# A change to a kernel

A Trainium2 kernel in Tile. Each change is traced through the code before it is run; then its result is given, and at the end why.

## The inputs

The reference program's inputs, by name, type and shape:

~~~text
x: float32 [32, 128, 128]
ctx_1024: float32 [32, 128, 128]
mask_1x1xSxS2_if1: int32 [1, 1, 128, 128]
L0_attn_w_qkv: float32 [384, 128]
L0_attn_w_out: float32 [128, 128]
L0_xattn_Wq: float32 [128, 128]
L0_xattn_bq: float32 [128]
L0_xattn_Wk: float32 [128, 128]
L0_xattn_bk: float32 [128]
L0_xattn_Wv: float32 [128, 128]
L0_xattn_bv: float32 [128]
L0_xattn_Wo: float32 [128, 128]
L0_xattn_bo: float32 [128]
L0_ffn_Wq: float32 [128, 128]
L0_ffn_Wk: float32 [128, 128]
L0_ffn_Wv: float32 [128, 128]
L0_ffn_Wo: float32 [128, 128]
L0_ffn_Wff: float32 [128, 128]
L1_attn_w_qkv: float32 [128, 384]
L1_xattn_Wq: float32 [128, 128]
L1_xattn_bq: float32 [128]
L1_xattn_Wk: float32 [128, 128]
L1_xattn_bk: float32 [128]
L1_xattn_Wv: float32 [128, 128]
L1_xattn_bv: float32 [128]
L1_xattn_Wo: float32 [128, 128]
L1_xattn_bo: float32 [128]
L1_ffn_W_up: float32 [64, 1024]
L1_ffn_A_up: float32 [64, 64, 32]
L1_ffn_B_up: float32 [64, 64, 32]
L1_ffn_scale_up: float32 [1]
L1_ffn_bias_up: float32 [4096]
L1_ffn_W_down: float32 [64, 4096]
L1_ffn_A_down: float32 [64, 32, 64]
L1_ffn_B_down: float32 [64, 32, 64]
L1_ffn_scale_down: float32 [1]
L1_ffn_bias_down: float32 [1024]
L2_attn_w_in: float32 [384, 128]
L2_attn_b_in: float32 [384]
L2_attn_conv_w: float32 [384, 3]
L2_attn_conv_b: float32 [384]
L2_attn_w1: float32 [64, 33]
L2_attn_b1: float32 [64]
L2_attn_w2: float32 [256, 64]
L2_attn_b2: float32 [256]
L2_attn_filt_bias: float32 [2, 128]
L2_attn_filt_decay: float32 [2, 128]
L2_attn_w_out: float32 [128, 128]
L2_attn_b_out: float32 [128]
L2_xattn_W_q: float32 [128, 128]
L2_xattn_b_q: float32 [128]
L2_xattn_W_k: float32 [128, 128]
L2_xattn_b_k: float32 [128]
L2_xattn_W_v: float32 [128, 128]
L2_xattn_b_v: float32 [128]
L2_xattn_W_out: float32 [128, 128]
L2_xattn_b_out: float32 [128]
L2_ffn_W1: float32 [512, 128]
L2_ffn_b1: float32 [512]
L2_ffn_W2: float32 [128, 512]
L2_ffn_b2: float32 [128]
L2_ffn_scale: float32 []
L3_attn_Wq: float32 [128, 1024]
L3_attn_Wk: float32 [128, 1024]
L3_attn_Wv: float32 [128, 1024]
L3_attn_W_pre_th: float32 [16, 16]
L3_attn_W_post_th: float32 [16, 16]
L3_attn_mem_k: float32 [16, 4, 64]
L3_attn_mem_v: float32 [16, 4, 64]
L3_attn_head_scale_params: float32 [1, 16, 1, 1]
L3_attn_Wg: float32 [128, 1024]
L3_attn_bg: float32 [1024]
L3_attn_Wo: float32 [1024, 128]
L3_xattn_wq: float32 [128, 128]
L3_xattn_bq: float32 [128]
L3_xattn_wk: float32 [128, 128]
L3_xattn_bk: float32 [128]
L3_xattn_wv: float32 [128, 128]
L3_xattn_bv: float32 [128]
L3_ffn_Wqkv: float32 [6, 128, 3072]
L3_ffn_q_scale: float32 [6, 64]
L3_ffn_k_scale: float32 [6, 64]
L3_ffn_Wo: float32 [6, 1024, 128]
L3_ffn_ln_g: float32 [6, 128]
L3_ffn_ln_b: float32 [6, 128]
L3_ffn_W1: float32 [6, 128, 682]
L3_ffn_b1: float32 [6, 682]
L3_ffn_W2: float32 [6, 341, 128]
L3_ffn_b2: float32 [6, 128]
~~~

## The kernel

This version passes the check below. Parts that the changes do not touch are left out, as marked.

~~~python
import math
from contextlib import ExitStack
import ml_dtypes
import numpy as np
import concourse.bacc as bacc
import concourse.bass as bass
import concourse.tile as tile
from concourse import mybir
from concourse.bass_utils import run_bass_kernel_spmd
from concourse.masks import make_identity
F32 = mybir.dt.float32
BF16 = mybir.dt.bfloat16
I32 = mybir.dt.int32
U32 = mybir.dt.uint32
# ... lines 15 to 17 left out
PSUM = bass.MemoryType.PSUM
DRAM = bass.MemoryType.DRAM
NB = 32
S = 128
D = 128
EPS = 1e-5
DEPTH = 6
# ... lines 25 to 83 left out
def _rows(i):
    out = {}
    for name, key in (("L0x_bv", "L0_xattn_bv"), ("L0x_bo", "L0_xattn_bo"), ("L1x_bv", "L1_xattn_bv"),
                      ("L1x_bo", "L1_xattn_bo"), ("L2a_bout", "L2_attn_b_out"), ("L2x_bv", "L2_xattn_b_v"),
                      ("L2x_bo", "L2_xattn_b_out"), ("L3x_bv", "L3_xattn_bv")):
        out[name] = np.asarray(i[key])
# ... lines 90 to 92 left out
def _constants():
    p = np.arange(128)
# ... lines 95 to 97 left out
    lin = (np.arange(128) / f(127)).astype(f)
    pe = np.sin((lin[:, None] * np.arange(33, dtype=f)[None, :] * f(10.0)).astype(f)).astype(f).T
    c["pe"] = np.stack([pe[:, ::-1], pe], axis=1)
    c["tw"] = np.broadcast_to(np.stack([lin[::-1], lin])[None], (128, 2, 128))
    small = [
        (p[:, None] % 32 // 8 == np.arange(4)),
        (p[:, None] // 32 == np.arange(4)),
        (p[:, None] // 64 == np.arange(2)),
        (p[:, None] % 32),
        (p[:, None] % 64),
        (p[:, None] // 4 == np.arange(32)),
        (p[:, None] // 2 == np.arange(64)),
        (p[:, None] % 8 == np.arange(8)),
        (p[:, None] == 2 * np.arange(8) + 1),
        (p[:, None] == np.arange(4)),
    ]
    c["small"] = np.concatenate([a.astype(f) for a in small], axis=1)
# ... lines 115 to 120 left out
    ], axis=1).astype(f)
    q, k = p[:, None], p[None, :]
    causal = np.where(k > q, f(-125.0), f(0.0))
    band = np.where((k > q) | (q > k + 32), f(-1.0e30), f(0.0))
    c["half"] = np.concatenate([np.tile(causal, (1, 4)), np.tile(band, (1, 4))], axis=1).astype(bf)
    a, ib, j = (p % 8)[:, None, None], np.arange(16)[None, :, None], np.arange(132)[None, None, :]
    c["mem"] = np.where(8 * ib + a < j - 4, f(FMASK), f(0.0)).reshape(128, 16 * 132)
    hide = np.full((128, 1360), -1.0e30, f)
    for ib in range(16):
        w = 32 * (ib // 4) + 36
        at = (0, 144, 416, 832)[ib // 4] + (ib % 4) * w
        hide[:, at:at + w] = np.where((8 * ib + p % 8)[:, None] < np.arange(w)[None] - 4, f(-1.0e30), f(0.0))
# ... lines 133 to 138 stand in the diff
    t = p.astype(f)
    fr = t[:, None] * inv[None, :]
    fr = np.concatenate([fr, fr], -1)
    base = ((half + f(0.4 * 64)) / f(1.4 * 64)).astype(f)
    power = (t - 64) / f(16)
    sc = np.power(base[None, :], power[:, None]).astype(f)
    sc = np.concatenate([sc, sc], -1)
    sgn = np.where(np.arange(64) < 32, f(-1), f(1))
    cos, sin = np.cos(fr).astype(f), (np.sin(fr) * sgn).astype(f)
    c["rot"] = np.stack([np.stack([cos * sc, sin * sc], 1), np.stack([cos / sc, sin / sc], 1)], 1).astype(f)
# ... lines 149 to 151 left out
for _n, _w in (("m4", 4), ("r4", 4), ("h2", 2), ("j32", 1), ("j64", 1), ("g32", 32), ("t64", 64), ("a8", 8),
# ... lines 153 to 155 left out
BIG = {n: j for j, n in enumerate(("anti", "shift", "bd", "lup", "ldn"))}
def _layout(i):
    mats, cols, rows = _mats(i), _cols(i), _rows(i)
    a = {
        "x": i["x"], "ctx": i["ctx_1024"],
        "mask": np.asarray(i["mask_1x1xSxS2_if1"]).reshape(128, 128),
        "mats": np.stack(list(mats.values()), axis=1),
        "cols": np.stack(list(cols.values()), axis=1),
        "rows": np.stack(list(rows.values()))[None],
    }
    wu = np.asarray(i["L1_ffn_W_up"]).reshape(64, 8, 128).transpose(2, 1, 0)
    a["wup"] = wu
    wd = np.asarray(i["L1_ffn_W_down"]).reshape(64, 64, 64).transpose(1, 2, 0)
    a["wdn"] = np.concatenate([wd, wd], axis=0)
    bu = np.asarray(i["L1_ffn_bias_up"]).reshape(64, 64)
    a["bup"] = np.concatenate([bu, bu], axis=0)
# ... lines 172 to 181 stand in the diff
    z = np.zeros((128, 4), b2.dtype)
    z[:, 0] = b2
    a["lb"] = np.stack([np.asarray(i["L2_ffn_b1"]), z.reshape(512)])
    a["aw"] = np.concatenate([np.asarray(i[f"L3_attn_W{n}"]) for n in "qkvg"], axis=1)
    a["awo"] = np.asarray(i["L3_attn_Wo"]).reshape(8, 128, 128).transpose(1, 0, 2)
    a["abg"] = np.asarray(i["L3_attn_bg"]).reshape(1, 1024)
    pre = np.repeat(np.asarray(i["L3_attn_W_pre_th"]).T, 8, axis=0)
    post = np.repeat(np.asarray(i["L3_attn_W_post_th"]).T, 8, axis=0)
    hs = np.broadcast_to(np.asarray(i["L3_attn_head_scale_params"]).reshape(1, 16), (128, 16))
    a["ath"] = np.concatenate([pre, post, hs], axis=1)
    a["abgT"] = np.asarray(i["L3_attn_bg"]).reshape(8, 128).T
    mv = np.asarray(i["L3_attn_mem_v"]).transpose(1, 0, 2).reshape(4, 1024)
    a["amvr"] = np.tile(np.concatenate([mv, np.zeros_like(mv)]), (16, 1))
    a["amk"] = np.asarray(i["L3_attn_mem_k"]).transpose(1, 0, 2).reshape(4, 1024)
    a["amv"] = np.asarray(i["L3_attn_mem_v"]).transpose(1, 0, 2).reshape(4, 1024)
    a["dqkv"] = i["L3_ffn_Wqkv"]
    a["dwo"] = np.asarray(i["L3_ffn_Wo"]).reshape(DEPTH, 8, 128, 128).transpose(0, 2, 1, 3)
# ... lines 199 to 201 left out
    w2 = np.concatenate([w2, np.asarray(i["L3_ffn_b2"])[:, None], np.zeros((DEPTH, 384 - 342, 128), w2.dtype)], axis=1)
    a["dw2"] = w2.reshape(DEPTH, 3, 128, 128).transpose(0, 2, 1, 3)
    qs = np.stack([np.asarray(i["L3_ffn_q_scale"]), np.asarray(i["L3_ffn_k_scale"])], axis=1)
    a["dqs"] = np.stack([qs, np.concatenate([qs[..., 32:], qs[..., :32]], -1)], axis=2).reshape(1, DEPTH * 256)
    a.update(_constants())
    return {n: np.ascontiguousarray(v) for n, v in a.items()}, list(mats), list(cols), list(rows)
class General:
    def __init__(self, ctx, tc, i, out, names):
# ... lines 210 to 212 left out
        self.mat_at = {n: j for j, n in enumerate(mats)}
        self.col_at = {n: j for j, n in enumerate(cols)}
        self.row_at = {n: j for j, n in enumerate(rows)}
        cp = self.cp = ctx.enter_context(tc.tile_pool(name="const", bufs=1))
        self.X = cp.tile([128, NB, 128], F32, name="X")
        self.load_x()
        def load(key, dt=F32, eng=None):
            src = i[key]
            t = cp.tile(list(src.shape), dt, name=key)
            (eng or nc.scalar).dma_start(out=t, in_=src)
            return t
        self.half = load("c_half", BF16)
        self.small = load("c_small")
        self.cols = load("cols")
        self.rows = load("rows")
        self.big = load("c_big")
        self.ident = cp.tile([128, 128], F32, name="ident")
# ... lines 230 to 237 left out
        self.mv = cp.tile([128, NB, 2], F32, name="mv")
        self.rstd = cp.tile([128, NB], F32, name="rstd")
# ... lines 240 to 243 left out
    def pools(self, es, pre=""):
        self.sp = es.enter_context(self.tc.tile_pool(name=pre + "small", bufs=4))
        self.ps2 = es.enter_context(self.tc.tile_pool(name=pre + "ps2", bufs=2, space=PSUM))
        self.ps1 = es.enter_context(self.tc.tile_pool(name=pre + "ps1", bufs=4, space=PSUM))
    general = True
    def run(self):
        for b in range(NB):
            self.stats(self.X[:, b, :], b)
        with self.tc.tile_pool(name="ctxT", bufs=1) as cx:
# ... lines 253 to 264 left out
    def some_mats(self, cx, lo, hi):
        self.mat_lo = lo
        self.mats = cx.tile([128, hi - lo, 128], F32, name="mats")
        for a, b in ((0, min(8, hi - lo)), (8, hi - lo)):
            if b > a:
                self.nc.scalar.dma_start(out=self.mats[:, a:b, :], in_=self.i["mats"][:, lo + a:lo + b, :])
    def col(self, n):
        j = self.col_at[n]
        return self.cols[:, j:j + 1]
    def row(self, n):
        return self.rows[0:1, self.row_at[n], :]
    def sm(self, n):
        a, b = SMALL[n]
        return self.small[:, a:b]
    def bg(self, n):
        return self.big[:, BIG[n], :]
    def p1(self, shape, name="p1"):
        return self.ps1.tile(shape, F32, tag="p1", name=name)
    def p2(self, shape, name="p2"):
        return self.ps2.tile(shape, F32, tag="p2", name=name)
    def mm(self, out, lhsT, rhs, start=True, stop=True):
        self.nc.tensor.matmul(out, lhsT=lhsT, rhs=rhs, start=start, stop=stop)
    def stats(self, src, b):
        st = self.sp.tile([128, 6], F32, tag="bnst", name="bnst")
        self.nc.vector.bn_stats(st, src)
        self.nc.vector.bn_aggr(self.mv[:, b, :], st)
# ... lines 291 to 294 left out
    def norm4(self, wk, src, b4, name="xn"):
        xn = wk.tile([128, 4, 128], F32, tag=name, name=name)
# ... lines 297 to 301 left out
    def trans4(self, wk, t, name="xnT"):
# ... lines 303 to 311 left out
    def context(self, cx):
        nc = self.nc
        self.ctxT = cx.tile([128, NB * 128], F32, name="ctxT")
        with self.tc.tile_pool(name="ctxin", bufs=2) as wk:
# ... lines 316 to 322 left out
    def mha(self, pre, cross, scale, causal=False, mask=None, out=True):
        nc, tc = self.nc, self.tc
        ob = f"{pre}_bo" in self.row_at
        with ExitStack() as es:
# ... lines 327 to 331 left out
            if mask is not None:
                mi = one.tile([128, 128], I32, name="mi")
                nc.sync.dma_start(out=mi, in_=mask)
                keep = one.tile([128, 128], F32, name="keep")
# ... lines 336 to 428 left out
    def l0_ffn(self):
        nc, tc = self.nc, self.tc
        scale = 128.0 ** -0.5
# ... lines 432 to 519 left out
    def top2(self, wk, logits, kind, G, L, tmask, jmul, jcol, M, n2):
        nc = self.nc
        v8 = wk.tile([128, 8], F32, tag="v8" + kind, name="v8")
        nc.vector.max(v8, logits)
        i8 = wk.tile([128, 8], U32, tag="i8" + kind, name="i8")
        nc.vector.max_index(i8, v8, logits)
        val = wk.tile([128, 2, 2], F32, tag="val" + kind, name="val")
# ... lines 527 to 533 left out
        R = wk.tile([128, 2, G, 2], F32, tag="R" + kind, name="R")
        nc.vector.tensor_tensor(R, val.unsqueeze(2).to_broadcast([128, 2, G, 2]),
                                tmask.unsqueeze(1).unsqueeze(3).to_broadcast([128, 2, G, 2]), ALU.mult)
        pr = self.p1([128, 2, G * 2], "pr")
        self.mm(pr.rearrange("p w g -> p (w g)"), L, R.rearrange("p w g k -> p (w g k)"))
        idx = wk.tile([128, G * 2], U32, tag="idx" + kind, name="idx")
        nc.vector.tensor_scalar(idx, pr[:, 0, :], jmul, jcol, ALU.mult, ALU.add)
        gate = wk.tile([128, G * 2, n2], F32, tag="gate" + kind, name="gate")
# ... lines 542 to 544 left out
    def gather(self, out, table, idx):
        self.nc.gpsimd.indirect_dma_start(
            out=out, out_offset=None, in_=table, in_offset=bass.IndirectOffsetOnAxis(ap=idx, axis=0))
    def l1_ffn(self):
        nc, tc, i = self.nc, self.tc, self.i
        with ExitStack() as es:
            wk = es.enter_context(tc.tile_pool(name="L1f", bufs=2))
            one = es.enter_context(tc.tile_pool(name="L1f1", bufs=1))
            gp = es.enter_context(tc.tile_pool(name="L1fg", bufs=8))
            wup = one.tile([128, 8, 64], F32, name="wup")
            nc.sync.dma_start(out=wup, in_=i["wup"])
            bup = one.tile([128, 64], F32, name="bup")
            nc.sync.dma_start(out=bup, in_=i["bup"])
            bdn = one.tile([128, 128], F32, name="bdn")
            nc.sync.dma_start(out=bdn, in_=i["bdn"])
            wdn = one.tile([128, 64, 64], F32, name="wdn")
            nc.sync.dma_start(out=wdn, in_=i["wdn"])
# ... lines 562 to 564 left out
            for blk in range(4):
                xn8 = wk.tile([128, 8, 128], F32, tag="xn8", name="xn8", bufs=1)
                xT8 = wk.tile([128, 8, 128], F32, tag="xT8", name="xT8", bufs=1)
                for j in range(8):
                    b = 8 * blk + j
                    nc.vector.tensor_scalar(xn8[:, j, :], self.X[:, b, :], self.mv[:, b, 0:1],
                                            self.rstd[:, b:b + 1], ALU.subtract, ALU.mult)
                for q in range(2):
                    p = self.p1([128, 4, 128])
                    for j in range(4):
                        nc.tensor.transpose(p[:, j, :], xn8[:, 4 * q + j, :], self.ident)
                    nc.scalar.copy(xT8[:, 4 * q:4 * q + 4, :], p)
                lp = self.p1([128, 64], "lp")
                xT = xT8.rearrange("d b (n s) -> d (b n) s", s=8)
                for s8 in range(8):
                    self.mm(lp, xT[:, :, s8], wup[:, s8, :], start=s8 == 0, stop=s8 == 7)
                lg = wk.tile([128, 64], F32, tag="lg", name="lg")
                nc.vector.tensor_copy(lg, lp)
                idx, gate = self.top2(wk, lg, "u", 32, self.bg("lup"), self.sm("g32"), 32.0, self.sm("j32"),
                                      self.sm("r4"), 4)
                for j in range(8):
                    hf, t0 = j % 2, 16 * (j // 2)
                    bdx = wk.tile([128, 16, 4, 8], F32, tag="bdx", name="bdx")
                    xr = wk.tile([128, 4, 4, 32], F32, tag="xr", name="xr")
                    nc.gpsimd.tensor_copy(xr, xn8[:, j, :].rearrange("p (d c) -> p d c", d=4).unsqueeze(2)
                                          .to_broadcast([128, 4, 4, 32]))
                    p = self.p1([128, 4, 16, 8])
                    for d4 in range(4):
                        nc.tensor.transpose(p[:, d4].rearrange("p n s -> p (n s)"),
                                            xr[:, d4].rearrange("p r c -> p (r c)"), self.ident)
                    keep = self.bg("bd").rearrange("p (n s) -> p n s", s=8).unsqueeze(1)
                    nc.vector.tensor_tensor(bdx.rearrange("p n d s -> p d n s"), p,
                                            keep.to_broadcast([128, 4, 16, 8]), ALU.mult)
                    gts = []
                    tp = self.p1([128, 4, 2, 64], "tp")
                    for g4 in range(4):
# ... lines 601 to 607 stand in the diff
                    tb = wk.tile([128, 8, 4, 64], F32, tag="tb", name="tb")
                    nc.vector.tensor_tensor(
                        tb, tp.rearrange("p g k c -> p (g k) c").unsqueeze(2).to_broadcast([128, 8, 4, 64]),
                        gate[:, 8 * j:8 * j + 8, :].unsqueeze(3).to_broadcast([128, 8, 4, 64]), ALU.mult)
                    hp = self.p2([128, 16, 64], "hp")
                    for g4 in range(4):
                        o = hp[64 * hf:64 * hf + 64, 4 * g4:4 * g4 + 4, :]
                        for k in range(2):
                            self.mm(o, gts[g4][:, k, 0:64], tb[:, 2 * g4 + k], start=k == 0, stop=k == 1)
                    h = slice(64 * hf, 64 * hf + 64)
                    ht = wk.tile([128, 16, 64], F32, tag="ht", name="ht")
                    nc.vector.scalar_tensor_tensor(ht[h], hp[h], self.col("scale_up")[h],
                                                   bup[h].unsqueeze(1).to_broadcast([64, 16, 64]), ALU.mult, ALU.add)
                    nc.scalar.activation(hbd[h, t0:t0 + 16, hf, :], ht[h], AF.Gelu)
                lp = self.p1([128, 64], "lp")
                hT = hbd.rearrange("p t f c -> p (t f) c")
                for c in range(64):
                    self.mm(lp, hT[:, :, c], wdn[:, c, :], start=c == 0, stop=c == 63)
                lg = wk.tile([128, 64], F32, tag="lg", name="lg")
                nc.vector.tensor_copy(lg, lp)
                idx, gate = self.top2(wk, lg, "d", 64, self.bg("ldn"), self.sm("t64"), 64.0, self.sm("j64"),
                                      self.sm("h2"), 2)
                yT = wk.tile([32, 2, 4, 64, 8], F32, tag="yT", name="yT", bufs=1)
                for t8 in range(8):
                    gts = []
                    tp = self.p1([128, 8, 2, 32], "tp")
                    for u in range(8):
# ... lines 635 to 641 stand in the diff
                    nc.vector.tensor_tensor(
                        tb, tp.rearrange("p g k c -> p (g k) c").unsqueeze(2).to_broadcast([128, 16, 2, 32]),
                        gate[:, 16 * t8:16 * t8 + 16, :].unsqueeze(3).to_broadcast([128, 16, 2, 32]), ALU.mult)
                    yp = self.p1([32, 8, 64], "yp")
                    for u in range(8):
                        for k in range(2):
                            self.mm(yp[:, u, :], gts[u][:, k, 32:64], tb[:, 2 * u + k], start=k == 0, stop=k == 1)
                    yv = yp.rearrange("p t (f d s) -> p f d t s", f=2, d=4)
                    for f in range(2):
                        nc.scalar.copy(yT[:, f, :, 8 * t8:8 * t8 + 8, :], yv[:, f])
                for j in range(8):
                    hf, t0 = j % 2, 16 * (j // 2)
                    b = 8 * blk + j
                    y = self.p1([128, 128], "y")
                    for d4 in range(4):
                        self.mm(y[:, 32 * d4:32 * d4 + 32], yT[:, hf, d4, t0:t0 + 16, :].rearrange("p t s -> p (t s)"),
                                self.ident[0:32, 0:32])
                    t = wk.tile([128, 128], F32, tag="yb", name="yb")
                    nc.vector.scalar_tensor_tensor(t, y, self.col("scale_down"), bdn, ALU.mult, ALU.add)
                    self.addx(b, t)
    def l2_attn(self):
        nc, tc, i = self.nc, self.tc, self.i
        with ExitStack() as es:
            wk = es.enter_context(tc.tile_pool(name="L2a", bufs=2))
            one = es.enter_context(tc.tile_pool(name="L2a1", bufs=1))
            dr = es.enter_context(tc.tile_pool(name="L2ad", bufs=1, space=DRAM))
            flt = dr.tile([2, 128, 256], F32, name="flt")
            with tc.tile_pool(name="L2af", bufs=1) as fp:
# ... lines 670 to 682 left out
                nc.vector.tensor_scalar(arg, ap, self.col("L2a_b1")[0:64], 10.0, ALU.add, ALU.mult)
# ... lines 684 to 695 left out
                for n in range(2):
                    hp = self.p1([128, 128], "hp1")
# ... lines 698 to 712 left out
            for b4 in range(NB // 4):
                xnT = self.trans4(wk, self.norm4(wk, self.X, b4))
                for c in range(3):
# ... lines 716 to 721 left out
                    nc.scalar.activation(cv, pad[:, :, 0:128], AF.Identity, bias=self.col(f"L2a_cb{c}"),
                                         scale=self.col(f"L2a_cw{c}0"))
# ... lines 724 to 726 left out
                    tp = self.p1([128, 4, 128], "tp")
# ... lines 728 to 739 left out
            for n, (src, gate, dst) in enumerate(((V, X0, X0), (X0, X1, X1))):
                for c in range(8):
                    T = tz.tile([128, 16, 128], F32, tag="T", name="T")
# ... lines 743 to 745 left out
                    yp = self.p1([128, 16, 32], "yp")
# ... lines 747 to 758 left out
    def l2_ffn(self):
        nc, tc, i = self.nc, self.tc, self.i
        sc4 = self.col("scale_lora")[0:4]
        with ExitStack() as es:
# ... lines 763 to 777 left out
            for b4 in range(NB // 4):
                xn = self.norm4(wk, self.X, b4)
# ... lines 780 to 788 left out
                tp = self.p1([4, 4, 128], "tp")
# ... lines 790 to 793 left out
                for j in range(4):
                    x = xnT[:, 128 * j:128 * j + 128]
                    hp = self.p1([128, 4, 128], "hp")
# ... lines 797 to 812 left out
    def l3_xattn(self):
        nc, tc = self.nc, self.tc
        scale = 128.0 ** -0.5
# ... lines 816 to 1002 left out
        nc.scalar.activation(th, gp, AF.Tanh, scale=0.5)
# ... lines 1004 to 1026 left out
    def l3_ffn(self):
        nc, tc, i = self.nc, self.tc, self.i
        with ExitStack() as es:
            one = es.enter_context(tc.tile_pool(name="L3f1", bufs=1))
            wt = es.enter_context(tc.tile_pool(name="L3fw", bufs=2))
# ... lines 1032 to 1045 left out
            for l in range(DEPTH):
# ... lines 1047 to 1056 left out
                tab = wt.tile([128, 2, 2, 64], F32, tag="tab", name="tab")
                nc.vector.tensor_tensor(tab.rearrange("p w c d -> p (w c d)"), p, rot, ALU.mult)
                with tc.tile_pool(name=f"L3fa{l}", bufs=2) as wk:
                    self.band_layer(wk, Z, zs2, va2, wqkv, wo, tab)
                with tc.tile_pool(name=f"L3ff{l}", bufs=2) as wk:
# ... lines 1062 to 1144 left out
    def gated_layer(self, wk, Z, l, w1, w2):
# ... lines 1146 to 1158 left out
        for b4 in range(NB // 4):
            xn = wk.tile([128, 4, 128], F32, tag="xn", name="xn")
            for j in range(4):
                b = 4 * b4 + j
                for src, o in ((Z[:, b, 0:64], 0), (H[:, b, :], 64)):
                    nc.vector.tensor_scalar(xn[:, j, o:o + 64], src, self.mv[:, b, 0:1], self.rstd[:, b:b + 1],
                                            ALU.subtract, ALU.mult)
            p = self.p1([128, 512])
            for j in range(4):
                nc.tensor.transpose(p[:, 128 * j:128 * j + 128], xn[:, j, :], self.ident)
            xT = wk.tile([128, 512], F32, tag="xT", name="xT")
            nc.scalar.activation(xT, p, AF.Identity, bias=self.col(f"L3f_b{l}"), scale=self.col(f"L3f_g{l}"))
            us = []
            for c in range(3):
                m = min(128, 341 - 128 * c)
                gp = self.p1([128, 512], "gp")
                self.mm(gp[0:m], w1[:, 341 + 128 * c:341 + 128 * c + m], xT)
                g = wk.tile([128, 512], F32, tag="g", name="g")
                nc.scalar.activation(g[0:m], gp[0:m], AF.Gelu, bias=self.col(f"L3f_b1{l}1{c}")[0:m])
                ap = self.p1([128, 512], "ap")
                self.mm(ap[0:m], w1[:, 128 * c:128 * c + m], xT)
                u = wk.tile([128, 512], F32, tag=f"u{c}", name=f"u{c}")
                nc.vector.scalar_tensor_tensor(u[0:m], ap[0:m], self.col(f"L3f_b1{l}0{c}")[0:m], g[0:m],
                                               ALU.add, ALU.mult)
                us.append((u, m))
# ... lines 1184 to 1193 left out
class Fast(General):
    LOW, HIGH = 1.0e-20, 1.0e25
    general = False
    def __init__(self, *a):
        super().__init__(*a)
        nc, cp = self.nc, self.cp
        self.cert = cp.tile([128, 2, 16], F32, name="cert")
        nc.vector.memset(self.cert, 1.0)
        self.bandT = cp.tile([128, 4, 128], BF16, name="bandT")
        nc.gpsimd.memset(self.bandT, 0.0)
        for sign, base in ((1, 0), (-1, 32)):
            nc.gpsimd.affine_select(out=self.bandT, in_=self.bandT, pattern=[[0, 4], [sign, 128]],
                                    compare_op=ALU.is_ge, fill=-1.0e30, base=base, channel_multiplier=-sign)
# ... lines 1207 to 1226 stand in the diff
        with ExitStack() as es:
# ... lines 1228 to 1234 stand in the diff
            self.l3_ffn()
    def look(self, recip):
        for f, op in enumerate((ALU.min, ALU.max)):
            self.nc.vector.tensor_reduce(self.cert[:, f, self.ncert:self.ncert + 1], recip, AX.XY, op)
        self.ncert += 1
    def verdict(self):
        nc = self.nc
        ext = self.cp.tile([128, 2], F32, name="ext")
        nc.vector.tensor_reduce(ext[:, 0:1], self.cert[:, 0, :], AX.X, ALU.min)
        nc.vector.tensor_reduce(ext[:, 1:2], self.cert[:, 1, :], AX.X, ALU.max)
# ... lines 1245 to 1251 left out
        with self.tc.tile_pool(name="psv", bufs=1, space=PSUM) as ps:
# ... lines 1253 to 1256 left out
    def prepared(self, wk, bank, pre, kind):
        nc = self.nc
        st = {"pre": pre, "kind": kind, "cross": kind in ("cross", "masked"), "out": kind != "plain"}
        if kind in ("causal", "masked"):
            drop = wk.tile([128, 4, 128], BF16, tag="drop", name="drop", bufs=1)
            if kind == "masked":
                mi = wk.tile([128, 128], I32, tag="mi", name="mi", bufs=1)
                nc.sync.dma_start(out=mi, in_=self.i["mask"])
                keep = wk.tile([128, 128], F32, tag="keep", name="keep", bufs=1)
                nc.vector.tensor_scalar(keep, mi, 0, None, ALU.not_equal)
                nc.vector.tensor_scalar(keep, keep, 1.0, 1.0e30, ALU.subtract, ALU.mult)
                p = bank([128, 128], "mp")
                nc.tensor.transpose(p, keep, self.ident)
# ... lines 1270 to 1276 left out
        if st["cross"]:
            st["qb"] = qb = wk.tile([128, 4], F32, tag="qb", name="qb")
            nc.vector.tensor_scalar(qb, self.sm("m4"), self.col(f"{pre}_bq"), None, ALU.mult)
# ... lines 1280 to 1293 left out
    def stream(self, stages, context=False):
        nc, tc = self.nc, self.tc
        M = NB * len(stages)
        with ExitStack() as es:
            wk = es.enter_context(tc.tile_pool(name="st", bufs=2))
            one = es.enter_context(tc.tile_pool(name="st1", bufs=1))
            p2 = es.enter_context(tc.tile_pool(name="stp2", bufs=2, space=PSUM))
            pa = es.enter_context(tc.tile_pool(name="stpa", bufs=2, space=PSUM))
            p1 = es.enter_context(tc.tile_pool(name="stp1", bufs=2, space=PSUM))
            def bank(shape, name):
                return p1.tile(shape, F32, tag="b", name=name)
# ... lines 1305 to 1314 left out
            T, G, E = {}, {}, {}
            def diagonal(t, groups, step):
                return bass.AP(t.tensor, t.offset, [list(t.ap[0]), [4 * step, groups], [step + 8, 4], [1, 8]])
            def normed(g):
                b = slice(4 * (g % 8), 4 * (g % 8) + 4)
                st = T[g // 8]
                v = wk.tile([128, 4], F32, tag="var", name="var")
                nc.vector.tensor_scalar(v, self.mv[:, b, 1], EPS, None, ALU.add)
                rstd = self.rsqrt(wk, v, "n")
                xn = wk.tile([128, 4, 128], F32, tag="xn", name="xn")
# ... lines 1325 to 1335 left out
                    nc.tensor.transpose(p[:, j, :], G[g]["xn"][:, j, :], self.ident)
# ... lines 1337 to 1339 left out
            def projected(g):
                st, s = T[g // 8], G[g]
                pre, cross, xnT = st["pre"], st["cross"], s["xnT"]
# ... lines 1343 to 1375 left out
            def scores(n):
                st, s, j = T[n // NB], G[n // 4], n % 4
                scale = (128.0 if st["kind"] == "keys" else 8.0) ** -0.5
# ... lines 1379 to 1421 left out
            def outputs(n):
# ... lines 1423 to 1426 left out
                tp = bank([128, 2, 2, 2, 2, 4, 8], "tp")
# ... lines 1428 to 1487 left out
            def second(g):
                st, s = T[g // 8], G[g]
                if st["kind"] == "keys":
                    z = unit(s, "z1")
                    p = bank([128, 4, 128], "zp")
                    for j in range(4):
                        nc.tensor.transpose(p[:, j, :], z[:, j, :], self.ident)
                    s["zT"] = wk.tile([128, 4, 128], F32, tag="zT", name="zT")
                    nc.scalar.copy(s["zT"], p)
            def third(g):
                st, s = T[g // 8], G[g]
# ... lines 1499 to 1503 left out
            def last(g):
                st, s = T[g // 8], G[g]
                if st["kind"] == "keys":
                    z = unit(s, "z1")
                    nc.scalar.activation(z, z, AF.Gelu)
# ... lines 1509 to 1511 left out
                del G[g]
            def context_group(g):
                t = wk.tile([128, 4, 128], F32, tag="ct", name="ct")
                nc.sync.dma_start(out=t, in_=self.i["ctx"][4 * g:4 * g + 4].rearrange("b s d -> s b d"))
                p = bank([128, 4, 128], "cp")
                for j in range(4):
                    nc.tensor.transpose(p[:, j, :], t[:, j, :], self.ident)
                nc.scalar.copy(self.ctxT[:, 512 * g:512 * g + 512], p.rearrange("p b s -> p (b s)"))
            for t in range(-4, M + 12):
                for fn, at in ((last, 9), (third, 7), (second, 6), (closed, 5), (features, 4)):
                    n = t - at
                    if n >= 0 and n % 4 == 3 and n < M:
                        fn(n // 4)
                n = t - 2
                if 0 <= n < M and n % 2 == 1:
                    outputs(n)
                if 0 <= t - 1 < M:
                    values(t - 1)
                if 0 <= t < M:
                    scores(t)
                for fn, ahead in ((projected, 1), (turned, 2), (normed, 4)):
                    n = t + ahead
                    if 0 <= n < M and n % 4 == 0:
# ... lines 1535 to 1542 stand in the diff
        t = wk.tile([128, n], F32, tag="rt" + name, name="rt")
        yi = y.bitcast(I32)
        nc.vector.tensor_scalar(yi, v.bitcast(I32), 1, None, ALU.logical_shift_right)
        nc.vector.tensor_scalar(yi, yi, -1.0, 1597463007.0, ALU.mult, ALU.add)
        for _ in range(3):
            nc.vector.tensor_tensor(t, y, y, ALU.mult)
            nc.vector.scalar_tensor_tensor(t, t, -0.5, v, ALU.mult, ALU.mult)
            nc.vector.scalar_tensor_tensor(y, t, 1.5, y, ALU.add, ALU.mult)
        return y
    def l3_ffn(self):
        if self.general:
            return super().l3_ffn()
        nc, tc, i = self.nc, self.tc, self.i
        N, G = DEPTH * NB, DEPTH * NB // 4
        with ExitStack() as es:
            one = es.enter_context(tc.tile_pool(name="L3f1", bufs=1))
            wt = es.enter_context(tc.tile_pool(name="L3fw", bufs=2))
            wk = es.enter_context(tc.tile_pool(name="L3f", bufs=2))
            p2 = es.enter_context(tc.tile_pool(name="L3fp2", bufs=3, space=PSUM))
            p1 = es.enter_context(tc.tile_pool(name="L3fp1", bufs=2, space=PSUM))
            def bank(shape, name):
                return p1.tile(shape, F32, tag="b", name=name)
            def banks(shape, name):
                return p2.tile(shape, F32, tag="b", name=name)
# ... lines 1567 to 1578 left out
            for b in range(NB):
                nc.vector.tensor_scalar(Z[:, b, :], self.X[:, b, :], self.mv[:, b, 0:1], self.rstd[:, b:b + 1],
                                        ALU.subtract, ALU.mult)
            W, S, F = {}, {}, {}
            def weights(l):
# ... lines 1584 to 1595 left out
                tab = wt.tile([128, 2, 2, 64], F32, tag="tab", name="tab")
# ... lines 1597 to 1606 left out
            def queries(n):
                wqkv, tab = W[n // NB][0], W[n // NB][4]
# ... lines 1609 to 1650 left out
            def scores(n):
# ... lines 1652 to 1654 left out
                for f in range(2):
# ... lines 1656 to 1664 left out
                    nc.scalar.activation(P.rearrange("p h q -> p (h q)"), sc.rearrange("p e c q -> p (e c q)"), AF.Exp,
                                         scale=8.0)
# ... lines 1667 to 1700 left out
            def ff_norm(g):
# ... lines 1702 to 1707 left out
                mv = wk.tile([128, 4, 2], F32, tag="fmv", name="fmv")
# ... lines 1709 to 1714 left out
                rstd = self.rsqrt(wk, v, "f")
                xn = wk.tile([128, 4, 128], F32, tag="xn", name="xn", bufs=1)
# ... lines 1717 to 1724 left out
                    nc.tensor.transpose(p[:, 128 * j:128 * j + 128], F[g]["xn"][:, j, :], self.ident)
                xT = wk.tile([128, 512], F32, tag="xT", name="xT", bufs=1)
# ... lines 1727 to 1779 left out
    def l3_attn(self):
# ... lines 1781 to 1784 left out
        with ExitStack() as es:
# ... lines 1786 to 1839 left out
            X, S = {}, {}
# ... lines 1841 to 1912 left out
            def ranked(n):
# ... lines 1914 to 1917 left out
                for ib in range(7, 14):
# ... lines 1919 to 1921 left out
                    R = ib - 6
# ... lines 1923 to 1957 left out
            def spread(n):
# ... lines 1959 to 1974 left out
                vp = self.p2([128, 1024], "vp")
                for u in range(2):
                    c = slice(512 * u, 512 * u + 512)
# ... lines 1978 to 1980 left out
            def gates(m):
                th = wk.tile([128, 8, 256], F32, tag="th", name="th", bufs=1)
                x = X[m // 2][:, 256 * (m % 2):256 * (m % 2) + 256]
                for c2 in range(4):
                    p = self.p1([128, 2, 256], "gp")
                    for c in range(2):
                        k = 128 * (2 * c2 + c)
                        self.mm(p[:, c, :], aw[:, 3, k:k + 128], x)
                    for c in range(2):
                        nc.scalar.activation(th[:, 2 * c2 + c, :], p[:, c, :], AF.Tanh, scale=0.5,
                                             bias=hb[:, 2 * c2 + c:2 * c2 + c + 1])
                T[m] = th
            def outputs(n):
                s = S.pop(n)
                aT, aM, v = aT2[n % 2], s["aM"], s["v"]
                op = self.p2([128, 8, 128], "op")
# ... lines 1997 to 2008 left out
                self.addx(n, y)
            T = {}
            normed(0)
            for t in range(NB + 5):
                if t % 4 == 3 and t + 1 < NB:
                    normed((t + 1) // 4)
                for fn, lag in ((mixed, 2), (outputs, 5), (spread, 4), (kept, 3), (dots, 1), (queries, 0), (ranked, 2)):
                    n = t - lag
                    if 0 <= n < NB:
                        if fn is spread and n % 2 == 0:
# ... lines 2019 to 2024 stand in the diff
    nc = tc.nc
    k = Fast(ctx, tc, i, out, names)
    k.all()
    bad = k.verdict()
    with tc.If(nc.values_load(bad, min_val=0, max_val=1) > 0):
        k.general = True
        k.load_x()
        General.all(k, "g")
    for g in range(4):
        nc.sync.dma_start(out=out[8 * g:8 * g + 8].rearrange("b s d -> s b d"), in_=k.X[:, 8 * g:8 * g + 8, :])
def kernel(**inputs):
    nc = bacc.Bacc("TRN2", target_bir_lowering=False, num_devices=1)
    arrays, *names = _layout({n: np.asarray(v) for n, v in inputs.items()})
    aps = {n: nc.dram_tensor(f"in_{n}", a.shape, mybir.dt.from_np(a.dtype), kind="ExternalInput").ap()
           for n, a in arrays.items()}
    out = nc.dram_tensor("out_x", (NB, S, D), F32, kind="ExternalOutput").ap()
    with tile.TileContext(nc) as tc, ExitStack() as ctx:
# ... lines 2042 to 2044 left out
~~~

## The check

Each version is built for the chip and then run in the instruction-level simulator with its race detector on. The run must end, and the outputs must be finite and agree with the reference within bounds. A version can fail by a data race, a semaphore race, a deadlock, NaN or inf, wrong values, a read of memory that it has not written, or a refusal by the build. The simulator fills memory that was never written with NaN and refuses most reads of bytes that still belong to an earlier tile. Tile gives a tile its slot at its first write; tiles of one tag take their slots in the order in which the code first writes them, while other ready work may be reordered; a deadlock over slots is found when the kernel is built.

## Change 1, to the kernel above

~~~diff
--- before.py
+++ after.py
@@ -133,6 +133,8 @@
     c["hide"] = hide.astype(bf)
     c["hide2"] = 2 * c["hide"][:, 348:1096].astype(f)
     c["pick"] = np.where(p[:, None] % 8 + 5 == np.arange(16), f(-1), f(0))
+    c["ldn2"] = (p[:, None] // 64 == p[None, :] // 64).astype(f)
+    c["tdn2"] = (p[:, None] % 64 == np.arange(64)).astype(f)
     c["own"] = (p[:, None] // 8 == np.arange(16)).astype(f)
     half = np.arange(0, 64, 2, dtype=f)
     inv = (f(1.0) / np.power(f(10000.0), half / f(64))).astype(f)
@@ -172,10 +174,10 @@
     a["bdn"] = np.tile(np.asarray(i["L1_ffn_bias_down"]).reshape(8, 128), (16, 1))
     au = np.asarray(i["L1_ffn_A_up"]).reshape(64, 64, 8, 4).transpose(0, 3, 2, 1).reshape(64, 32, 64)
     bu = np.asarray(i["L1_ffn_B_up"]).transpose(0, 2, 1)
-    a["tup"] = np.concatenate([au, bu], axis=2).reshape(64 * 32, 128)
+    a["tup"] = np.concatenate([au, bu], axis=2).reshape(64, 32 * 128)
     ad = np.asarray(i["L1_ffn_A_down"]).reshape(64, 8, 4, 64).transpose(0, 3, 2, 1).reshape(64, 64, 32)
     bd = np.asarray(i["L1_ffn_B_down"]).transpose(0, 2, 1)
-    a["tdn"] = np.concatenate([ad, bd], axis=2).reshape(64 * 64, 64)
+    a["tdn"] = np.concatenate([ad, bd], axis=2).reshape(64, 64 * 64)
     a["fw1"] = np.asarray(i["L2_attn_w1"]).T
     a["fw2"] = np.asarray(i["L2_attn_w2"]).T
     b2 = np.asarray(i["L2_ffn_b2"])
@@ -601,7 +603,7 @@
                         g = 4 * j + g4
                         gt = gp.tile([128, 2, 128], F32, tag="gt", name="gt")
                         for k in range(2):
-                            self.gather(gt[:, k, :], i["tup"], idx[:, 2 * g + k:2 * g + k + 1])
+                            self.gather(gt[:, k, :], i["tup"].rearrange("e (i c) -> (e i) c", c=128), idx[:, 2 * g + k:2 * g + k + 1])
                         gts.append(gt)
                         w = bdx[:, 4 * g4:4 * g4 + 4].rearrange("p r d s -> p (r d s)")
                         self.mm(tp[:, g4], w, gt[:, :, 64:128])
@@ -635,7 +637,7 @@
                         t = 8 * t8 + u
                         gt = gp.tile([128, 2, 64], F32, tag="gd", name="gd", bufs=12)
                         for k in range(2):
-                            self.gather(gt[:, k, :], i["tdn"], idx[:, 2 * t + k:2 * t + k + 1])
+                            self.gather(gt[:, k, :], i["tdn"].rearrange("e (i c) -> (e i) c", c=64), idx[:, 2 * t + k:2 * t + k + 1])
                         gts.append(gt)
                         self.mm(tp[:, u], hbd[:, t].rearrange("p f c -> p (f c)"), gt[:, :, 0:32])
                     tb = wk.tile([128, 16, 2, 32], F32, tag="td", name="td")
@@ -1207,20 +1209,26 @@
         self.bandT = self.bandT.rearrange("p c q -> p (c q)")
         self.ncert = 0
     def all(self):
+        m = self.mat_at
+        cuts = (0, m["L2a_in0"], m["L3x_q"], len(m))
         with self.tc.tile_pool(name="ctxT", bufs=1) as cx:
-            self.some_mats(cx, 0, self.mat_at["L3x_q"])
+            self.some_mats(cx, *cuts[0:2])
             self.ctxT = cx.tile([128, NB * 128], F32, name="ctxT")
             with self.tc.tile_pool(name="small0", bufs=4) as self.sp:
                 for b in range(NB):
                     self.stats(self.X[:, b, :], b)
                 self.stream((("L0a", "causal"), ("L0x", "cross"), ("L0f", "keys"), ("L1a", "plain"), ("L1x", "masked")),
                             context=True)
+        with self.tc.tile_pool(name="small3", bufs=4) as self.sp:
+            self.l1_ffn()
+        with self.tc.tile_pool(name="ctxT1", bufs=1) as cx:
+            self.some_mats(cx, *cuts[1:3])
+            self.ctxT = cx.tile([128, NB * 128], F32, name="ctxT")
             with ExitStack() as es:
                 self.pools(es, "a")
-                self.l1_ffn()
                 self.l2_attn()
             with self.tc.tile_pool(name="small1", bufs=4) as self.sp:
-                self.stream((("L2x", "cross"),))
+                self.stream((("L2x", "cross"),), context=True)
             with ExitStack() as es:
                 self.pools(es, "b")
                 self.l2_ffn()
@@ -1228,7 +1236,7 @@
             self.pools(es, "c")
             self.l3_attn()
             with self.tc.tile_pool(name="ctxT2", bufs=1) as cx:
-                self.some_mats(cx, self.mat_at["L3x_q"], len(self.mat_at))
+                self.some_mats(cx, *cuts[2:4])
                 self.context(cx)
                 self.l3_xattn()
         with self.tc.tile_pool(name="small2", bufs=4) as self.sp:
@@ -1535,8 +1543,8 @@
                         if fn is normed and n % NB == 0:
                             T[n // NB] = self.prepared(wk, bank, *stages[n // NB])
                         fn(n // 4)
-                if context and 0 <= t < NB and t % 4 == 2:
-                    context_group(t // 4)
+                if context and -2 <= t < NB - 2 and t % 4 == 2:
+                    context_group((t + 2) // 4)
     def rsqrt(self, wk, v, name):
         nc, n = self.nc, v.shape[-1]
         y = wk.tile([128, n], F32, tag="ry" + name, name="ry")
@@ -2019,6 +2027,193 @@
                             gates(n // 2)
                         fn(n)
             self.look(den)
+    def gates(self, wk, p1, logits, n, L, tmask, scale):
+        nc = self.nc
+        v8 = wk.tile([128, 8], F32, tag="v8", name="v8")
+        nc.vector.max(v8, logits)
+        i8 = wk.tile([128, 8], U32, tag="i8", name="i8")
+        nc.vector.max_index(i8, v8, logits)
+        idx = wk.tile([128, 2], U32, tag="idx", name="idx")
+        nc.vector.tensor_scalar(idx, i8[:, 0:2], 63, None, ALU.min)
+        e = wk.tile([128, 2], F32, tag="e", name="e")
+        val = wk.tile([128, 2], F32, tag="val", name="val")
+        nc.vector.tensor_tensor(e[:, 0:1], v8[:, 1:2], v8[:, 0:1], ALU.subtract)
+        nc.scalar.activation(e[:, 0:1], e[:, 0:1], AF.Exp)
+        nc.vector.tensor_scalar(e[:, 1:2], e[:, 0:1], 1.0, None, ALU.add)
+        nc.vector.reciprocal(val[:, 0:1], e[:, 1:2])
+        nc.vector.tensor_tensor(val[:, 1:2], e[:, 0:1], val[:, 0:1], ALU.mult)
+        R = wk.tile([128, n, 2], F32, tag="R", name="R")
+        nc.vector.scalar_tensor_tensor(R, val.unsqueeze(1).to_broadcast([128, n, 2]), scale,
+                                       tmask.unsqueeze(2).to_broadcast([128, n, 2]), ALU.mult, ALU.mult)
+        p = p1.tile([128, n * 2], F32, tag="b", name="pr")
+        self.mm(p, L, R.rearrange("p g k -> p (g k)"))
+        gate = wk.tile([128, n * 2], F32, tag=f"gate{n}", name="gate")
+        nc.vector.tensor_copy(gate, p)
+        return idx, gate
+    def whole(self, wk, out, table, idx):
+        t = wk.tile([128, 4096], F32, tag="whole", name="whole", bufs=2)
+        self.gather(t, table, idx)
+        self.nc.sync.dma_start(out=out, in_=t)
+    def l1_ffn(self):
+        if self.general:
+            return super().l1_ffn()
+        nc, tc, i = self.nc, self.tc, self.i
+        with ExitStack() as es:
+            wk = es.enter_context(tc.tile_pool(name="L1f", bufs=2))
+            one = es.enter_context(tc.tile_pool(name="L1f1", bufs=1))
+            dr = es.enter_context(tc.tile_pool(name="L1fd", bufs=2, space=DRAM))
+            p2 = es.enter_context(tc.tile_pool(name="L1fp2", bufs=3, space=PSUM))
+            p1 = es.enter_context(tc.tile_pool(name="L1fp1", bufs=2, space=PSUM))
+            def bank(shape, name):
+                return p1.tile(shape, F32, tag="b", name=name)
+            def banks(shape, name):
+                return p2.tile(shape, F32, tag="b", name=name)
+            def load(key, shape):
+                t = one.tile(shape, F32, name=key)
+                nc.sync.dma_start(out=t, in_=i[key])
+                return t
+            wup, bup, bdn = load("wup", [128, 8, 64]), load("bup", [128, 64]), load("bdn", [128, 128])
+            wdn, ldn, tdn = load("wdn", [128, 64, 64]), load("c_ldn2", [128, 128]), load("c_tdn2", [128, 64])
+            A, B, C = {}, {}, {}
+            def routed(k):
+                b8 = slice(8 * k, 8 * k + 8)
+                v = wk.tile([128, 8], F32, tag="var", name="var")
+                nc.vector.tensor_scalar(v, self.mv[:, b8, 1], EPS, None, ALU.add)
+                rstd = self.rsqrt(wk, v, "n")
+                xn = wk.tile([128, 8, 128], F32, tag="xn8", name="xn8")
+                for j in range(8):
+                    nc.vector.tensor_scalar(xn[:, j, :], self.X[:, 8 * k + j, :], self.mv[:, 8 * k + j, 0:1],
+                                            rstd[:, j:j + 1], ALU.subtract, ALU.mult)
+                nc.gpsimd.tensor_tensor(self.X[:, b8, :], self.X[:, b8, :], bdn.unsqueeze(1).to_broadcast([128, 8, 128]),
+                                        ALU.add)
+                xT = wk.tile([128, 8, 128], F32, tag="xT8", name="xT8", bufs=1)
+                for q in range(2):
+                    p = bank([128, 4, 128], "xp")
+                    for j in range(4):
+                        nc.tensor.transpose(p[:, j, :], xn[:, 4 * q + j, :], self.ident)
+                    nc.scalar.copy(xT[:, 4 * q:4 * q + 4, :], p)
+                lp = bank([128, 64], "lp")
+                x = xT.rearrange("d b (n s) -> d (b n) s", s=8)
+                for s in range(8):
+                    self.mm(lp, x[:, :, s], wup[:, s, :], start=s == 0, stop=s == 7)
+                lg = wk.tile([128, 64], F32, tag="lg", name="lg")
+                nc.vector.tensor_copy(lg, lp)
+                idx, gate = self.gates(wk, p1, lg, 32, self.bg("lup"), self.sm("g32"), self.col("scale_up"))
+                tab = dr.tile([2, 128, 4096], F32, tag="tup", name="tup")
+                for c in range(2):
+                    self.whole(wk, tab[c], i["tup"], idx[:, c:c + 1])
+                A[k] = (xn, gate, tab)
+            def first(k):
+                xn, gate, tab = A.pop(k)
+                h = wk.tile([128, 64, 64], F32, tag="h", name="h")
+                for m in range(4):
+                    hp = [banks([128, 2, 512], "hp") for _ in range(2)]
+                    G, TB = [], []
+                    for f in range(2):
+                        j = 2 * m + f
+                        gt = wk.tile([128, 4, 2, 128], F32, tag="gt", name="gt", bufs=4)
+                        for c in range(2):
+                            nc.sync.dma_start(out=gt[:, :, c, :],
+                                              in_=tab[c, 16 * j:16 * j + 16].rearrange("(g r) (i c) -> (r i) g c", g=4,
+                                                                                       c=128))
+                        xr = wk.tile([128, 4, 4, 32], F32, tag="xr", name="xr")
+                        nc.gpsimd.tensor_copy(xr, xn[:, j, :].rearrange("p (d c) -> p d c", d=4).unsqueeze(2)
+                                              .to_broadcast([128, 4, 4, 32]))
+                        p = bank([128, 4, 16, 8], "bx")
+                        for d in range(4):
+                            nc.tensor.transpose(p[:, d].rearrange("p n s -> p (n s)"),
+                                                xr[:, d].rearrange("p r c -> p (r c)"), self.ident)
+                        bdx = wk.tile([128, 16, 4, 8], F32, tag="bdx", name="bdx")
+                        keep = self.bg("bd").rearrange("p (n s) -> p n s", s=8).unsqueeze(1)
+                        nc.vector.tensor_tensor(bdx.rearrange("p n d s -> p d n s"), p,
+                                                keep.to_broadcast([128, 4, 16, 8]), ALU.mult)
+                        tp = bank([128, 4, 2, 64], "tp")
+                        for g in range(4):
+                            w = bdx[:, 4 * g:4 * g + 4].rearrange("p r d s -> p (r d s)")
+                            self.mm(tp[:, g], w, gt[:, g, :, 64:128])
+                        tb = wk.tile([128, 8, 64], F32, tag="tb", name="tb", bufs=3)
+                        nc.vector.tensor_tensor(tb, tp.rearrange("p g k c -> p (g k) c"),
+                                                gate[:, 8 * j:8 * j + 8].unsqueeze(2).to_broadcast([128, 8, 64]),
+                                                ALU.mult)
+                        G.append(gt)
+                        TB.append(tb)
+                    for g in range(4):
+                        for c in range(2):
+                            for r in range(4):
+                                for f in range(2):
+                                    o = hp[r // 2][64 * f:64 * f + 64, r % 2, 64 * g:64 * g + 64]
+                                    q = slice(32 * r, 32 * r + 32)
+                                    self.mm(o, G[f][q, g, c, 0:64], TB[f][q, 2 * g + c, :], start=c == 0, stop=c == 1)
+                    ht = wk.tile([128, 4, 4, 64], F32, tag="ht", name="ht")
+                    for u in range(2):
+                        nc.vector.tensor_tensor(ht[:, :, 2 * u:2 * u + 2, :].rearrange("p g r c -> p r g c"),
+                                                hp[u][:, :, 0:256].rearrange("p r (g c) -> p r g c", g=4),
+                                                bup.unsqueeze(1).unsqueeze(1).to_broadcast([128, 2, 4, 64]), ALU.add)
+                    nc.scalar.activation(h[:, 16 * m:16 * m + 16, :], ht.rearrange("p g r c -> p (g r) c"), AF.Gelu)
+                B[k] = h
+            def rerouted(k):
+                h = B[k]
+                lp = banks([128, 2, 512], "lp2")
+                for c in range(64):
+                    for f in range(2):
+                        q = slice(64 * f, 64 * f + 64)
+                        self.mm(lp[q, f, 0:64], h[q, :, c], wdn[q, c, :], start=c == 0, stop=c == 63)
+                lg = wk.tile([128, 64], F32, tag="lg", name="lg")
+                for f in range(2):
+                    nc.vector.tensor_copy(lg[64 * f:64 * f + 64], lp[64 * f:64 * f + 64, f, 0:64])
+                idx, gate = self.gates(wk, p1, lg, 64, ldn, tdn, 1.0)
+                tab = dr.tile([2, 128, 4096], F32, tag="tdn", name="tdn")
+                for c in range(2):
+                    self.whole(wk, tab[c], i["tdn"], idx[:, c:c + 1])
+                C[k] = (gate, tab)
+            def second(k):
+                h = B.pop(k)
+                gate, tab = C.pop(k)
+                for m in range(4):
+                    yT = wk.tile([32, 2, 4, 16, 8], F32, tag="yT", name="yT", bufs=1)
+                    for w in range(2):
+                        t0 = 16 * m + 8 * w
+                        gd = wk.tile([128, 8, 2, 64], F32, tag="gd", name="gd", bufs=4)
+                        for c in range(2):
+                            for f in range(2):
+                                src = tab[c, 64 * f + t0:64 * f + t0 + 8]
+                                nc.sync.dma_start(out=gd[64 * f:64 * f + 64, :, c, :],
+                                                  in_=src.rearrange("u (o c) -> o u c", c=64))
+                        tp = banks([128, 2, 512], "td")
+                        for u in range(8):
+                            for f in range(2):
+                                q = slice(64 * f, 64 * f + 64)
+                                self.mm(tp[q, f, 64 * u:64 * u + 64], h[q, t0 + u, :], gd[q, u, :, 0:32])
+                        tb = wk.tile([128, 16, 32], F32, tag="tdb", name="tdb")
+                        for f in range(2):
+                            q = slice(64 * f, 64 * f + 64)
+                            nc.vector.tensor_tensor(tb[q], tp[q, f].rearrange("p (u c) -> p u c", c=32),
+                                                    gate[q, 2 * t0:2 * t0 + 16].unsqueeze(2).to_broadcast([64, 16, 32]),
+                                                    ALU.mult)
+                        yp = banks([128, 2, 512], "yp")
+                        for u in range(8):
+                            for c in range(2):
+                                for f in range(2):
+                                    q = slice(64 * f, 64 * f + 64)
+                                    self.mm(yp[0:32, f, 32 * u:32 * u + 32], gd[q, u, c, 32:64], tb[q, 2 * u + c, :],
+                                            start=c == 0, stop=c == 1)
+                        for f in range(2):
+                            nc.scalar.copy(yT[:, f, :, 8 * w:8 * w + 8, :],
+                                           yp[0:32, f, 0:256].rearrange("p (t d s) -> p d t s", d=4, s=8))
+                    y = bank([128, 2, 128], "y")
+                    for f in range(2):
+                        for d in range(4):
+                            self.mm(y[:, f, 32 * d:32 * d + 32], yT[:, f, d].rearrange("p t s -> p (t s)"),
+                                    self.ident[0:32, 0:32])
+                    b = 8 * k + 2 * m
+                    x = self.X[:, b:b + 2, :]
+                    nc.vector.scalar_tensor_tensor(x, y, self.col("scale_down"), x, ALU.mult, ALU.add)
+                    for f in range(2):
+                        self.stats(self.X[:, b + f, :], b + f)
+            for fn, k in ((routed, 0), (routed, 1), (first, 0), (rerouted, 0), (routed, 2), (first, 1), (rerouted, 1),
+                          (second, 0), (routed, 3), (first, 2), (rerouted, 2), (second, 1), (first, 3), (rerouted, 3),
+                          (second, 2), (second, 3)):
+                fn(k)
 STAGES = ("l0_attn", "l0_xattn", "l0_ffn", "l1_attn", "l1_xattn", "l1_ffn", "l2_attn", "l2_xattn", "l2_ffn",
           "l3_attn", "l3_xattn")
 def tile_decoder(ctx, tc, i, out, names):
~~~

### Trace

1. Hunks in order.
- Constants: `ldn2` [128,128] and `tdn2` [128,64] are added.
- `tup` becomes [64,4096]; `tdn` becomes [64,4096].
- The two General gathers rearrange these back to rows of 128 and 64.
- `Fast.all`: three `mats` ranges; `l1_ffn` runs outside `ctxT` under `small3` with no `pools()`; `ctxT1` gets a new `ctxT`, filled by `context=True`.
- `context_group` moves four ticks earlier.
- New `gates`, `whole`, `Fast.l1_ffn`: SBUF pools `L1f` (bufs 2), `L1f1`; DRAM pool `L1fd` (bufs 2); PSUM `L1fp2` (3 slots) and `L1fp1` (2 slots), both tag `b`.

2. Layout. `"e (i c) -> (e i) c"` with c=128 gives 2048 rows, c=64 gives 4096 rows: the old shapes, so the General path is unchanged.

3. Context. `-2 <= t < 30` and `t % 4 == 2` give t = -2, 2, ..., 26, groups 0 to 7. With `L2x` as the first stage, `projected(0)` runs at t=-1 (n = t+1 = 0), after group 0 at t=-2; `projected(7)` at t=27 follows group 7 at t=26. Each read follows its write. Whether every L2 matrix lies at or after `L2a_in0` depends on `_mats`, which is left out.

4. PSUM space. `banks([128, 2, 512])` is 4 KiB, two banks, times 3 is six banks. The largest `bank` tiles ([128,4,128], [128,4,16,8], [128,4,2,64]) are one bank each, times 2. The total is 8 of 8, with the stream's pools closed.

5. PSUM slots. In `first`, both `hp` tiles are live, leaving one of three; their readers need only `bup`. In `second`, `tp` is released after the `tb` products and `yp` after the copies. In `p1`, `bx` is read by `bdx` before `tp` needs the other slot. No cycle forms.

6. SBUF slots over the order routed0, routed1, first0, rerouted0, routed2, first1, rerouted1, second0. `xn8` (2): routed2 takes the slot freed by first0. `gate32`: the same pattern. `h` (2): h0 and h1 live, second0 precedes first2. `gate64`: two live, second0 precedes rerouted2; second1 precedes rerouted3 and first3. `gt` (4) and `tb` (3) hold two at once. All close.

7. SBUF space in `l1_ffn`, KiB per partition. `L1f`: xn8 8, xT8 4, lg 0.5, whole 32, h 32, gt 16, xr 4, bdx 4, tb 6, ht 8, yT 4, gd 16, tdb 4, R 1, gates 1.5: about 141. `L1f1`: 2 + 0.25 + 0.5 + 16 + 0.5 + 0.25 = 19.5. `X` 16, `half` 2, `big` 2.5, `bandT` 1, `ident` 0.5. That gives about 183; `rows`, `cols` and lines 230 to 237 and 240 to 243 are left out, so the total cannot be closed, but the printed part leaves about 25 KiB.

8. Row tiles in `first`. The operands `G[f][q, ...]` start at partition 32r, r = 0..3, and the output starts at 64f; the Trainium skill, "TensorE: Matmul & The Clock Gate", allows tile positions at 0/32/64/96. The output `hp[r // 2][..., r % 2, ...]` gives each r its own bank: hp0 bank 0, hp0 bank 1, hp1 bank 0, hp1 bank 1. Within one bank only row tile r writes, with f selecting disjoint quadrants. In `rerouted` and `second`, row tile 64f writes bank f of `lp`, `tp`, `yp`. No two row tiles share a bank.

9. Accumulation flags. In `first`, for bank r and quadrants of f: g=0,c=0 starts columns 0:64; g=0,c=1 adds; g=1,c=0 starts 64:128 only after g=0 finished. The start for f=1 clears partitions 64 to 127 only, so the open group of f=0 keeps its bits: the Trainium skill, "PSUM — Partial Sum Buffer", limits the clear to bank times written quadrants. `yp` follows the same u, c order per bank. `lp2` holds one group per bank.

10. Unwritten reads. `hp[u][:, :, 0:256]` is written for g 0..3, both f. `lp[q, f, 0:64]` and `tp[q, f]` are read on the written half only. `yT` is filled over w 0,1; `h` over m 0..3; `y` over f, d.

11. Up path values. Token row p of `lp` is 16b+n. `tab[c, 16j:16j+16]` with `(g r) (i c) -> (r i) g c` puts token 4g+r, row i at partition 32r+i, the old `idx*32 + j32` layout. The DRAM side merges `(r i)`: r steps 4096, i steps 128 with 32 values, 4096, so it merges. `gate[:, 8j:8j+8]` covers global groups 4j..4j+3, both c. The old `tb` masked by `r4` over K=128; slicing K to 32r:32r+32 is the same sum. `scale_up` now enters through R before the sum, equal when the column holds one broadcast scalar; `_cols` is left out. `ht` index (g r) equals token n, so `h[64f+a, 16m+n]` matches `hbd`. Softmax of two logits: 1/(1+e), e/(1+e).

12. Down path. `lg[64f+t]` is token (f, t). `ldn2` and `tdn2` give `gate[64f+x, 2t+c] = val[64f+t, c]`. `gd[64f+o, u, c]` reads `tab[c, 64f+t0+u]`, matching. `tp` = h(K=64, M=64) against 2×32 columns; `tb` index (u c) matches `gate[q, 2*t0:2*t0+16]`. 

13. Width of `yp`. The old code wrote `yp[:, u, :]` with 64 columns, (f d s) = 2·4·8, from `tb` [2,32] masked by `h2`. Now each f has 32 columns per u, 256 in all, split `(t d s)` = 8·4·8. The count agrees. `y[:, f]` rows are (t s) = batch b+f's 128 positions, with b = 8k+2m and j = 2m+f.

14. Bias and statistics. `bdn` is added to `X[:, b8]` in `routed` after `xn` reads it; Tile orders that write after the reads. The result is X + bdn + scale·y as before. `second(k)` rewrites `mv` for its own batches only, after `routed(k)` read them; `routed(3)` uses batches 24 to 31, untouched until `second(3)`. Does `l2_attn` need `self.rstd` refreshed? `norm4` and lines 291 to 294 are left out; `addx` is replaced by update plus `stats`.

15. Operands. `tensor_tensor(tb[q], tp[q, f], gate[q])` has one PSUM and one SBUF input. The `x` update has PSUM `y`, SBUF `x` and a pointer scalar all from partition 0. GpSimd touches SBUF only. `ALU.min` on U32 below 64 is exact and bounds the gather to 64 rows. `gather` moves a 16 KiB row per partition; the Trainium skill does not say a limit on that. The bounce SBUF to DRAM tile to SBUF runs through pool tiles, so Tile tracks it. The SBUF-side DMA patterns take partitions from dim 0 only.

16. Weighing. No certain fault appears in the printed lines. The riskiest new access is the row-tiled accumulation into `hp`, closed by `hp[r // 2][64 * f:64 * f + 64, r % 2, ...]`. Residual risks: a build refusal of the partition-96 operand or the wide gather, then space and the unseen `mats` order. The forecast is a pass.

Verdict before the run: it passes the check (chance of passing: 62 in 100).

### Result

The version passed the check. It also gave the right result on a Trainium2 chip.

## Why change 1 passed

A near version read memory that it had not written, or went out of bounds:

~~~text
RuntimeError: Attempt to read data for sbuf tensor ctxT_13510 (id: 1290) accessed memory that's potentially conflicting with
  - xn8_10600 (line 2083, 
~~~

From that version to this one:

~~~diff
--- before.py
+++ after.py
@@ -1544,6 +1544,6 @@
                             T[n // NB] = self.prepared(wk, bank, *stages[n // NB])
                         fn(n // 4)
-                if context and 0 <= t < NB and t % 4 == 2:
-                    context_group(t // 4)
+                if context and -2 <= t < NB - 2 and t % 4 == 2:
+                    context_group((t + 2) // 4)
     def rsqrt(self, wk, v, name):
         nc, n = self.nc, v.shape[-1]
~~~

The weak place is the second `ctxT`. `l1_ffn` now runs between two pools, so `ctxT1` allocates a fresh `ctxT`, which `self.stream((("L2x", "cross"),), context=True)` must fill itself. The deciding rule comes from the check and the message: a read traced before its bytes are written can find what an earlier tile left, and the simulator refuses most such reads.

`projected(g)` runs at t = 4g-1. The near version's `0 <= t < NB and t % 4 == 2` writes group g at t = 4g+2, three ticks late. `L2x` is cross from group 0, so the first read meets unwritten bytes. The message names `ctxT_13510` against `xn8_10600`, a tile of the closed `L1f` pool. The reader is likely `projected(0)` at t = -1; its lines are left out and the message does not name it.

`-2 <= t < NB - 2` with `context_group((t + 2) // 4)` writes group g at t = 4g-2, one tick ahead, for g = 0 to 7.

The late timing stood in the original kernel. There the only stream with `context=True` began with `("L0a", "causal")`, so the first cross `projected` came at t = 31, after group 7 at t = 30. No chip run of the near version is shown.

The trace in hindsight. Step 3 decided it: group 0 at t = -2 before `projected(0)` at t = -1, group 7 at t = 26 before t = 27. Step 16 ranked `hp` as riskiest; the near version broke at `ctxT` instead.

Steps resting on left-out lines include step 3 (that `projected(g)` reads only group g, and the `_mats` order), step 7 (`rows`, `cols`, other constants), step 11 (`scale_up` as one scalar) and step 14 (`rstd`, `addx`).

The result settles the open doubts for these inputs: the build accepted the partition-96 operands, the 16 KiB gather rows and the space, and the chip run gave right values.

To carry over. When a software-pipelined loop is reused with a different first stage or a freshly allocated buffer, compute for each group the tick of its write and the tick of its first read, starting with group 0.
